# A change to a kernel

A Trainium2 kernel in raw Bass. Each change is traced through the code before it is run; then its result is given, and at the end why.

## The inputs

From the reference program:

~~~python
kernel_name = 'mk_adj_resnorm_d4_adj_r2_8dc669'
~~~

The reference program's inputs, by name, type and shape:

~~~text
x: float32 [32, 256, 256]
adj: float32 [32, 256, 256]
nodemask: bool [32, 256]
L0_gnn_W: float32 [256, 512]
L1_gnn_W1: float32 [256, 256]
L1_gnn_b1: float32 [256]
L1_gnn_W2: float32 [256, 256]
L1_gnn_b2: float32 [256]
L1_gnn_W3: float32 [256, 256]
L1_gnn_b3: float32 [256]
L2_gnn_W_qkv: float32 [256, 1536]
L2_gnn_W_out: float32 [512, 256]
L2_gnn_b_out: float32 [256]
L3_gnn_W_qk: float32 [128, 256]
L3_gnn_W_v: float32 [256, 256]
~~~

## The kernel

This version passes the check below. Parts that the changes do not touch are left out, as marked.

~~~python
from contextlib import ExitStack
import numpy as np
import concourse.bass as bass
from concourse import mybir
F32 = mybir.dt.float32
F32R = mybir.dt.float32r
ALU = mybir.AluOpType
ACT = mybir.ActivationFunctionType
AX = mybir.AxisListType
def graph_blocks_kernel(nc, x_d, adj_d, nodemask, xT_d, adjT_d, w0_d, w123_d, L1_b1, L1_b2, L1_b3, wqkv_d, wout_d,
                        L2_bout, w3_d, out):
    G, N, F = out.shape
    P = 128
    NT = N // P
    FT = F // P
    D = 64
    HEADS = wout_d.shape[0] * wout_d.shape[1] // D
    PAIRS = HEADS // 2
    INNER = HEADS * D
    LN_EPS, DEG_EPS = 1e-5, 1e-6
    MIX = 0.33
    ADJS = 4
    QK_SCALE = D ** -0.5
    BIG = 2.0 ** 100
    L3C = 2 * D + F
    HALF = 16
# ... lines 27 to 29 left out
    with ctx:
        def sb(name, shape, dt=F32):
            return ctx.enter_context(nc.sbuf_tensor(name, shape, dt))
        def sem(name):
            return ctx.enter_context(nc.semaphore(name))
        def sems(name, n=2):
            return [sem(f"{name}_{i}") for i in range(n)]
# ... lines 37 to 47 left out
        w0 = [sb(f"w0_{s}", [P, FT, 2 * F], F32R) for s in "hl"]
# ... lines 49 to 109 left out
        early_sup, early_hidT = ([o[:, 2 * i:2 * i + 2] for o in oT] for i in range(2))
        def fT_of(g):
            return x3T if g == 1 else fT
        def sup_of(g):
            return early_sup if g == 1 else sup
        def hid_of(g):
            return x3_pre if g == 1 else hid
        def hidT_of(g):
            return early_hidT if g == 1 else hidT
        bn = sb("bn", [P, 4, NT, 6])
        mv = sb("mv", [P, 4, NT, 2])
        rstd = sb("rstd", [P, 4, NT])
        psum = ctx.enter_context(nc.psum_tensor("psum", [P, 8, 512], F32))
        SUP0 = 0
        SELF = 2
        AGG = 3
        X1T = 2
        GCN = 5
        X2T = 3
        VALUES = 6
        Y = 4
        X3T = 4
        PROJ3 = 0
        ADJK = 4
        GATE_ROW = 5
        GATE_COL = 5
        SUP = (5, 4, 1)
        HID = (1, 5)
        QK = (3, 6, 1, 0)
        SCORES = (2, 6, 4, 0)
        PROBT = ((6, 1), (7, 6), (2, 3), (5, 0))
        PV = (6, 7, 1, 0)
        MASK = 0
        def bank(n):
            return psum[:, n]
        def bank2(n):
            return psum[:, n:n + 2]
        def halves(ap):
            return ap.rearrange("p (a b) -> p a b", a=2)
        dma_w0, dma_w123 = sems("dma_w0"), sems("dma_w123", 3)
        (dma_mask, dma_w3, dma_wqkv, dma_wout, dma_biases) = (
            sem(n) for n in ("dma_mask", "dma_w3", "dma_wqkv", "dma_wout", "dma_biases"))
        dma_x, dma_adj, dma_mask_row, dma_out = (sems(n) for n in ("dma_x", "dma_adj", "dma_mask_row", "dma_out"))
        dma_xT, dma_adjT = sems("dma_xT"), sems("dma_adjT")
        pool_const, pool_ident = sem("pool_const"), sem("pool_ident")
        pool_var, pool_rstd = sems("pool_var", 4), sems("pool_rstd", 4)
        (pe_mask, pe_w0, pe_w3, pe_xT, pe_adjT, pe_sup0, pe_self, pe_agg, pe_x1T, pe_gcn, pe_x2T, pe_v,
         pe_qk, pe_scores, pe_probT, pe_pv, pe_y, pe_x3T, pe_proj3, pe_adjk, pe_gate_row, pe_gate_col) = (
            sem(n) for n in ("pe_mask", "pe_w0", "pe_w3", "pe_xT", "pe_adjT", "pe_sup0", "pe_self", "pe_agg",
                             "pe_x1T", "pe_gcn", "pe_x2T", "pe_v", "pe_qk", "pe_scores", "pe_probT", "pe_pv",
                             "pe_y", "pe_x3T", "pe_proj3", "pe_adjk", "pe_gate_row", "pe_gate_col"))
        pe_sup, pe_hid = sems("pe_sup", 3), sems("pe_hid")
        (act_w, act_mask, act_mask_fp, act_xT, act_adjT, act_deg, act_exp_adj, act_minus_big, act_sup0, act_self,
         act_x1T, act_x2T, act_v, act_qk, act_exp, act_probT, act_oT, act_x3T, act_qkv3, act_gate_exp,
         act_gate_col) = (
# ... lines 165 to 180 left out
        def once(g):
            return min(g + 1, G)
        def nth(g, p):
            return min(PAIRS * g + p + 1, PAIRS * G)
        def nth2(g, p, i):
            return min(2 * (PAIRS * g + p) + i + 1, 2 * PAIRS * G)
        def live(g):
            return 0 <= g < G
        def loaded(g):
            return 16 * (g // 2 + 1)
        def reuse(eng, semaphore, n):
            if n > 0:
                eng.wait_ge(semaphore, n)
        W0, W1, W2, W3TH, W_QKV, W_OUT, W_LAST = 1, 3, 4, 5, 6, 8, 9
        BIAS_DMAS = 4
        FIRST, LAST = 5, G + 1
# ... lines 197 to 199 left out
            def fetch(dst, src, g, semaphore):
                sp.dma_start(dst[:, g % 2], src[bass.ds(g, 1)].rearrange("g p n f -> (g p) n f")) \
                    .then_inc(semaphore[g % 2], 16)
            def load_x(g):
                fetch(xT_sb, xT_d, g, dma_xT)
            def load_adjT(g):
                fetch(adjT_sb, adjT_d, g, dma_adjT)
            def load_adj(g):
                fetch(adj_sb, adj_d, g, dma_adj)
            def load_nodes(g):
                fetch(x_sb, x_d, g, dma_x)
                sp.dma_start(mask_row[:, g % 2], nodemask[bass.ds(g, 1)].broadcast_to([P, N])) \
                    .then_inc(dma_mask_row[g % 2], 16)
            def load_rest(g):
                load_adjT(g)
                load_adj(g)
                load_nodes(g)
# ... lines 217 to 226 left out
            def store(g):
                b = g % 2
                sp.wait_ge(dve_y, once(g))
                sp.dma_start(out_d[bass.ds(g, 1)].rearrange("g p n f -> (g p) n f"), y_sb[:, b]) \
                    .then_inc(dma_out[b], 16)
            sp.dma_start(mask_all_u8[:, :], nodemask).then_inc(dma_mask, 16)
            load_x(0)
            def load_w0(half):
                sp.dma_start(w0_raw[:, :, (1 - half) * F:(2 - half) * F], w0_d[half]).then_inc(dma_w0[half], 16)
            def load_w123(i):
                sp.dma_start(w123_raw[:, i], w123_d[i]).then_inc(dma_w123[i], 16)
# ... lines 238 to 286 left out
            def slot(s):
                norm_rstd(3, s - 4)
                norm_rstd(1, s)
                norm_rstd(2, s - 2)
                norm_rstd(0, s + 1)
            def first_graphs():
                norm_rstd(0, 0)
                norm_rstd(0, 1)
                norm_rstd(1, 0)
                norm_rstd(0, 2)
                norm_rstd(1, 1)
                norm_rstd(1, 2)
                norm_rstd(2, 0)
                norm_rstd(0, 3)
                norm_rstd(2, 1)
                norm_rstd(1, 3)
                norm_rstd(0, 4)
                norm_rstd(3, 0)
                norm_rstd(1, 4)
                norm_rstd(2, 2)
                norm_rstd(0, 5)
            def last_graphs():
                norm_rstd(3, G - 3)
                norm_rstd(2, G - 1)
                norm_rstd(3, G - 2)
                norm_rstd(3, G - 1)
# ... lines 313 to 317 left out
        def _(act):
            def copy(dst, src, scale=1.0):
                return nc.scalar.activation(dst, src, ACT.Copy, scale=scale)
            def weight_hi(dst, src):
                return copy(dst, src).then_inc(act_w, 1)
            def w0_hi(half):
                act.wait_ge(dma_w0[half], 16)
                cols = slice((1 - half) * F, (2 - half) * F)
                weight_hi(w0[0][:, :, cols], w0_raw[:, :, cols])
            def w123_hi(i):
                act.wait_ge(dma_w123[i], 16)
                weight_hi(w123[0][:, i], w123_raw[:, i])
            def wqkv_hi(k):
                act.wait_ge(dma_wqkv, 16)
                weight_hi(wqkv[0][:, k].rearrange("p i (h d) -> p i h d", d=D),
                          wqkv_raw[:, k].rearrange("p (h i d) -> p i h d", i=3, d=D))
            def wout_hi():
                act.wait_ge(dma_wout, 16)
                weight_hi(wout[0][:, :, :], wout_raw[:, :, :])
            def w3_hi():
                act.wait_ge(dma_w3, 16)
                weight_hi(w3[0][:, :, :], w3_raw[:, :, :])
            def masks():
                act.wait_ge(dma_mask, 16)
                copy(mask_all[:, :], mask_all_u8[:, :]).then_inc(act_mask_fp, 1)
                act.wait_ge(pe_mask, 1)
                copy(mask_col[:, :, :], bank(MASK)[:, 0:NT * G].rearrange("p (t g) -> p t g", t=NT))
                copy(big_col[:, :, :], bank(MASK)[:, 0:NT * G].rearrange("p (t g) -> p t g", t=NT), scale=BIG) \
                    .then_inc(act_mask, 1)
            def x_hi(g):
                if not live(g):
                    return
                act.wait_ge(dma_xT[g % 2], loaded(g))
                copy(fT_of(g)[0][:, :, :], xT_sb[:, g % 2]).then_inc(act_xT, 1)
            def adj_hi(g):
                if not live(g):
                    return
                act.wait_ge(dma_adjT[g % 2], loaded(g))
                copy(adjT[0][:, g % ADJS], adjT_sb[:, g % 2]).then_inc(act_adjT, 1)
            def degrees(g):
                if not live(g):
                    return
                act.wait_ge(dma_adj[g % 2], loaded(g))
                reuse(act, dve_rdeg, once(g - 1))
                for t in range(NT):
                    last = nc.scalar.activation(adj_junk[:, t], adj_sb[:, g % 2, t], ACT.Copy,
                                                accum_out=deg[:, t:t + 1])
                last.then_inc(act_deg, 1)
            def adj_exp(g):
                if not live(g):
                    return
                act.wait_ge(dma_adj[g % 2], loaded(g))
                reuse(act, dve_extra, once(g - 1))
                nc.scalar.activation(exp_adj[:, :, :], adj_sb[:, g % 2], ACT.Exp, scale=-1.0) \
                    .then_inc(act_exp_adj, 1)
            def mask_bias(g):
                if not live(g):
                    return
                act.wait_ge(dma_mask_row[g % 2], loaded(g))
                if g == 0:
                    act.wait_ge(act_mask, 1)
                for t in range(NT):
                    last = nc.scalar.activation(minus_big[:, g % 2, t], mask_row[:, g % 2], ACT.Copy,
                                                bias=-BIG, scale=big_col[:, t, g:g + 1])
                last.then_inc(act_minus_big, 1)
            def sup0_hi(g):
                if not live(g):
                    return
                if g == 1:
                    act.wait_ge(pe_sup0, once(g))
                elif g == 2:
                    act.wait_ge(pe_sup0, once(g))
                else:
                    reuse(act, pe_gcn, once(g - 1))
                    act.wait_ge(pe_sup0, once(g))
                copy(sup_of(g)[0][:, :, :], halves(bank(SUP0))).then_inc(act_sup0, 1)
            def self_copy(g):
                if not live(g):
                    return
                act.wait_ge(pe_self, once(g))
                reuse(act, dve_agg, once(g - 1))
                copy(self_part[:, :, :], halves(bank(SELF))).then_inc(act_self, 1)
            def x1_hi(g):
                if not live(g):
                    return
                act.wait_ge(pe_x1T, once(g))
                copy(fT_of(g)[0][:, :, :], halves(bank(X1T))).then_inc(act_x1T, 1)
            def sup_hi(layer, g):
                if not live(g):
                    return
                act.wait_ge(pe_sup[layer], once(g))
                copy(sup_of(g)[0][:, :, :], halves(bank(SUP[layer]))).then_inc(act_sup[layer], 1)
            def hidden(layer, g):
                if not live(g):
                    return
                if g == 0 and layer == 0:
                    act.wait_ge(dma_biases, 16 * BIAS_DMAS)
                act.wait_ge(pe_hid[layer], once(g))
                for h in range(FT):
                    last = nc.scalar.activation(hid_of(g)[:, h], bank(HID[layer])[:, h * N:(h + 1) * N], ACT.Relu,
                                                bias=(b1_col, b2_col)[layer][:, h:h + 1])
                last.then_inc(act_hid[layer], 1)
            def hidden_hi(layer, g):
                if not live(g):
                    return
                act.wait_ge(act_hid[layer], once(g))
                copy(hidT_of(g)[0][:, :, :], hid_of(g)[:, :, :]).then_inc(act_hid_hi[layer], 1)
            def x2_hi(g):
                if not live(g):
                    return
                act.wait_ge(pe_x2T, once(g))
                copy(x2T[0][:, :, :], halves(bank(X2T))).then_inc(act_x2T, 1)
            def values(g):
                if not live(g):
                    return
                act.wait_ge(pe_v, once(g))
                copy(v_sb[:, :, :], bank2(VALUES), scale=MIX).then_inc(act_v, 1)
            def qk_hi(g, p):
                if not live(g):
                    return
                act.wait_ge(pe_qk, nth(g, p))
                if p == 2:
                    act.wait_ge(pe_scores, nth(g, p - 2))
                copy(qkT[0][:, p % 2], halves(bank(QK[p]))).then_inc(act_qk, 1)
            def exps(g, p, i):
                if not live(g):
                    return
                act.wait_ge(dve_scores, nth2(g, p, i))
                for h in range(2):
                    last = nc.scalar.activation(prob[:, p % 2, i, h], prob[:, p % 2, i, h], ACT.Exp,
                                                bias=shift[:, p % 2, h, i:i + 1], scale=-1.0,
                                                accum_out=psum_exp[:, p % 2, h, i:i + 1])
                last.then_inc(act_exp, 1)
            def probs_t(g, p, h):
                if not live(g):
                    return
                act.wait_ge(pe_probT, nth2(g, p, h))
                copy(probT[:, p % 2, h], halves(bank(PROBT[p][h]))).then_inc(act_probT, 1)
            def out_hi(g, p):
                if not live(g):
                    return
                act.wait_ge(pe_pv, nth(g, p))
                copy(oT[0][:, p], bank(PV[p])[:, 0:N]).then_inc(act_oT, 1)
            def x3_hi(g):
                if not live(g):
                    return
                act.wait_ge(pe_x3T, once(g))
                copy(x3T[0][:, :, :], halves(bank(X3T))).then_inc(act_x3T, 1)
            def tail_qkv(g):
                if not live(g):
                    return
                act.wait_ge(pe_proj3, once(g))
                copy(qkv3[:, :, :], bank2(PROJ3)[:, :, 0:L3C]).then_inc(act_qkv3, 1)
            def gate_exps(g):
                if not live(g):
                    return
                act.wait_ge(dve_gate_shift, once(g))
                nc.scalar.activation(gate_exp[:, :], bank(GATE_ROW)[0:1, 0:N], ACT.Exp, bias=gate_shift[:, :],
                                     scale=-1.0, accum_out=gate_sum[:, :]).then_inc(act_gate_exp, 1)
            def gate_column(g):
                if not live(g):
                    return
                act.wait_ge(pe_gate_col, once(g))
                copy(gate_col[:, :], bank(GATE_COL)[:, 0:NT]).then_inc(act_gate_col, 1)
            def slot(s):
                probs_t(s - 3, 2, 0)
# ... lines 484 to 500 left out
                adj_exp(s)
                exps(s - 2, 1, 1)
                mask_bias(s - 1)
                adj_hi(s)
                sup_hi(2, s - 1)
                sup0_hi(s)
                values(s - 2)
                self_copy(s)
                qk_hi(s - 2, 3)
                gate_column(s - 4)
                probs_t(s - 2, 0, 0)
                probs_t(s - 2, 0, 1)
                probs_t(s - 2, 1, 0)
                probs_t(s - 2, 1, 1)
# ... lines 515 to 527 left out
            def first_graphs():
                x_hi(0)
                w0_hi(0)
                w0_hi(1)
                adj_hi(0)
                sup0_hi(0)
                x_hi(1)
                degrees(0)
                self_copy(0)
                mask_bias(0)
                adj_exp(0)
                adj_hi(1)
                w123_hi(0)
                w123_hi(1)
                sup0_hi(1)
# ... lines 543 to 562 left out
                mask_bias(1)
                sup_hi(0, 1)
                x2_hi(0)
                hidden(0, 1)
                hidden_hi(0, 1)
                sup0_hi(2)
                adj_exp(2)
                qk_hi(0, 0)
                qk_hi(0, 1)
                self_copy(2)
                sup_hi(1, 1)
                exps(0, 0, 0)
                exps(0, 0, 1)
                exps(0, 1, 0)
                exps(0, 1, 1)
                qk_hi(0, 2)
# ... lines 579 to 614 left out
                adj_exp(3)
                exps(1, 1, 0)
                hidden_hi(1, 2)
                degrees(3)
                degrees(4)
                exps(1, 1, 1)
                self_copy(3)
                sup_hi(2, 2)
                sup0_hi(3)
                values(1)
                qk_hi(1, 3)
                probs_t(1, 0, 0)
                probs_t(1, 0, 1)
                probs_t(1, 1, 0)
                probs_t(1, 1, 1)
                exps(1, 2, 0)
# ... lines 631 to 655 left out
                exps(2, 0, 1)
                exps(2, 1, 0)
                exps(2, 1, 1)
                qk_hi(2, 2)
                hidden(1, 3)
                hidden_hi(1, 3)
                self_copy(4)
                adj_exp(4)
                sup_hi(2, 3)
                mask_bias(3)
                sup0_hi(4)
                values(2)
                qk_hi(2, 3)
                gate_column(0)
                probs_t(2, 0, 0)
                probs_t(2, 0, 1)
                x2_hi(3)
                probs_t(2, 1, 0)
# ... lines 674 to 732 left out
        def _(dve):
            V_ = nc.vector
            def f32(ap):
                return ap.bitcast(F32)
            def lo(dst, src, hi_part):
                return V_.tensor_tensor(dst, src, f32(hi_part), ALU.subtract)
            def weight_lo(dst, src, hi_part, number, last=True):
                dve.wait_ge(act_w, number)
                step = lo(dst, src, hi_part)
                if last:
                    step.then_inc(dve_w, 1)
            def wqkv_lo(k):
                for i in range(3):
                    weight_lo(wqkv[1][:, k, i].rearrange("p (h d) -> p h d", d=D),
                              wqkv_raw[:, k].rearrange("p (h i d) -> p i h d", i=3, d=D)[:, i],
                              wqkv[0][:, k, i].rearrange("p (h d) -> p h d", d=D), W_QKV + k, last=i == 2)
            def w0_lo(half):
                cols = slice((1 - half) * F, (2 - half) * F)
                weight_lo(w0[1][:, :, cols], w0_raw[:, :, cols], w0[0][:, :, cols], W0 + half)
            def w123_lo(i):
                weight_lo(w123[1][:, i], w123_raw[:, i], w123[0][:, i], W1 + i)
            def wout_lo():
                weight_lo(wout[1][:, :, :], wout_raw[:, :, :], wout[0][:, :, :], W_OUT)
            def w3_lo():
                weight_lo(w3[1][:, :, :], w3_raw[:, :, :], w3[0][:, :, :], W_LAST)
            def norm_sums(k, src):
                for t in range(NT):
                    last = V_.bn_stats(out=bn[:, k, t], in_=src[:, t])
                last.then_inc(dve_bn[k], 1)
# ... lines 762 to 773 left out
            def norm_mean(k, g):
                if not live(g):
                    return
                dve.wait_ge(dve_bn[k], once(g))
                for t in range(NT):
                    last = V_.bn_aggr(out=mv[:, k, t], in_=bn[:, k, t])
                last.then_inc(dve_mv[k], 1)
            def norm_apply(k, g):
# ... lines 782 to 789 left out
                for t in range(NT):
                    last = V_.tensor_scalar(dst[:, t], src[:, t], mv[:, k, t, 0:1], rstd[:, k, t:t + 1],
                                            ALU.subtract, ALU.mult)
                last.then_inc(dve_y if k == 3 else dve_x[k], 1)
            def x_lo(g):
                if not live(g):
                    return
                dve.wait_ge(act_xT, once(g))
                lo(fT_of(g)[1][:, :, :], xT_sb[:, g % 2], fT_of(g)[0][:, :, :]).then_inc(dve_xT, 1)
            def adj_lo(g):
                if not live(g):
                    return
                dve.wait_ge(act_adjT, once(g))
                lo(adjT[1][:, g % ADJS], adjT_sb[:, g % 2], adjT[0][:, g % ADJS]).then_inc(dve_adjT, 1)
            def degrees(g):
                if not live(g):
                    return
                dve.wait_ge(act_deg, once(g))
                V_.tensor_scalar(rdeg[:, :], deg[:, :], DEG_EPS, None, ALU.max).then_inc(dve_deg, 1)
                dve.wait_ge(dve_deg, once(g))
                V_.reciprocal(rdeg[:, :], rdeg[:, :]).then_inc(dve_rdeg, 1)
            def adj_sum(g):
                if not live(g):
                    return
                dve.wait_ge(act_exp_adj, once(g))
                V_.tensor_tensor(exp_adj[:, :, :], exp_adj[:, :, :], adj_sb[:, g % 2], ALU.add) \
                    .then_inc(dve_adj_sum, 1)
# ... lines 817 to 827 left out
                                                   op0=ALU.mult, op1=ALU.mult)
                last.then_inc(dve_extra, 1)
            def sup0_lo(g):
                if not live(g):
                    return
                dve.wait_ge(act_sup0, once(g))
                lo(sup_of(g)[1][:, :, :], halves(bank(SUP0)), sup_of(g)[0][:, :, :]).then_inc(dve_sup0, 1)
            def aggregate(g):
                if not live(g):
                    return
                dve.wait_ge(pe_agg, once(g))
                dve.wait_ge(act_self, once(g))
                dve.wait_ge(dve_rdeg, once(g))
                for t in range(NT):
                    last = V_.scalar_tensor_tensor(out=x1_pre[:, t], in0=bank(AGG)[:, t * F:(t + 1) * F],
                                                   scalar=rdeg[:, t:t + 1], in1=self_part[:, t],
                                                   op0=ALU.mult, op1=ALU.add)
                last.then_inc(dve_agg, 1)
            def relu_residual(g):
                if not live(g):
                    return
                dve.wait_ge(dma_x[g % 2], loaded(g))
                dve.wait_ge(dve_agg, once(g))
                V_.scalar_tensor_tensor(out=x1_pre[:, :, :], in0=x1_pre[:, :, :], scalar=0.0, in1=x_sb[:, g % 2],
                                        op0=ALU.max, op1=ALU.add).then_inc(dve_x1_pre, 1)
            def bias_sum(dst, src, row):
                return V_.tensor_tensor(dst, src, row[:, :].unsqueeze(1).broadcast_to([P, NT, F]), ALU.add)
            def x1_bias(g):
                if not live(g):
                    return
                if g == 0:
                    dve.wait_ge(dma_biases, 16 * BIAS_DMAS)
                bias_sum(x1_b3[:, :, :], x1[:, :, :], b3_row).then_inc(dve_x1_b3, 1)
            def x2_bias(g):
                if not live(g):
                    return
                bias_sum(x2_bout[:, g % 2], x2[:, :, :], bout_row).then_inc(dve_x2_bout, 1)
            def x1_lo(g):
                if not live(g):
                    return
                dve.wait_ge(act_x1T, once(g))
                lo(fT_of(g)[1][:, :, :], halves(bank(X1T)), fT_of(g)[0][:, :, :]).then_inc(dve_x1T, 1)
            def sup_lo(layer, g):
                if not live(g):
                    return
                dve.wait_ge(act_sup[layer], once(g))
                lo(sup_of(g)[1][:, :, :], halves(bank(SUP[layer])), sup_of(g)[0][:, :, :]).then_inc(dve_sup[layer], 1)
            def hidden_lo(layer, g):
                if not live(g):
                    return
                dve.wait_ge(act_hid_hi[layer], once(g))
                lo(hidT_of(g)[1][:, :, :], hid_of(g)[:, :, :], hidT_of(g)[0][:, :, :]).then_inc(dve_hid[layer], 1)
            def gcn_out(g):
                if not live(g):
                    return
                dve.wait_ge(pe_gcn, once(g))
                V_.tensor_tensor(x2_pre[:, :, :], halves(bank(GCN)), x1_b3[:, :, :], ALU.add) \
                    .then_inc(dve_x2_pre, 1)
            def x2_lo(g):
                if not live(g):
                    return
                dve.wait_ge(act_x2T, once(g))
                lo(x2T[1][:, :, :], halves(bank(X2T)), x2T[0][:, :, :]).then_inc(dve_x2T, 1)
            def qk_lo(g, p):
                if not live(g):
                    return
                dve.wait_ge(act_qk, nth(g, p))
                lo(qkT[1][:, p % 2], halves(bank(QK[p])), qkT[0][:, p % 2]).then_inc(dve_qk, 1)
# ... lines 896 to 906 left out
            def recip_sums(g, p):
                if not live(g):
                    return
                dve.wait_ge(act_exp, nth2(g, p, 1))
                dve.wait_ge(act_exp, nth2(g, p, 0))
                V_.reciprocal(rsum[:, p % 2], psum_exp[:, p % 2]).then_inc(dve_rsum, 1)
# ... lines 913 to 922 left out
            def out_lo(g, p):
                if not live(g):
                    return
                dve.wait_ge(act_oT, nth(g, p))
                lo(oT[1][:, p], bank(PV[p])[:, 0:N], oT[0][:, p]).then_inc(dve_oT, 1)
            def attention_out(g):
                if not live(g):
                    return
                dve.wait_ge(pe_y, once(g))
                dve.wait_ge(dve_x2_bout, once(g))
                V_.tensor_tensor(x3_pre[:, :, :], halves(bank(Y)), x2_bout[:, g % 2], ALU.add) \
                    .then_inc(dve_x3_pre, 1)
            def x3_lo(g):
                if not live(g):
                    return
                dve.wait_ge(act_x3T, once(g))
                lo(x3T[1][:, :, :], halves(bank(X3T)), x3T[0][:, :, :]).then_inc(dve_x3T, 1)
# ... lines 940 to 956 left out
            def gate_maximum(g):
                if not live(g):
                    return
                dve.wait_ge(pe_gate_row, once(g))
                V_.tensor_reduce(gate_shift[:, :], bank(GATE_ROW)[0:1, 0:N], AX.X, ALU.min).then_inc(dve_gate_shift, 1)
# ... lines 962 to 1328 left out
        def _(pe):
            mm = nc.tensor.matmul
            HI, LO = 0, 1
            ALL = ((0, 0), (0, 1), (1, 0))
            LEFT_LATE = (((0, 0), (0, 1)), ((1, 0),))
            RIGHT_LATE = (((0, 0), (1, 0)), ((0, 1),))
            def product(dst, terms, passes=ALL, opens=True, closes=True):
                steps = [(left[a], right[b]) for left, right in terms for a, b in passes]
                for n, (left, right) in enumerate(steps):
                    last = mm(dst, left, right, start=opens and n == 0, stop=closes and n == len(steps) - 1)
                return last
            def cut(parts, *index):
                return [a[index] for a in parts]
            A = slice(None)
            def block_of(i, size=P):
                return slice(i * size, (i + 1) * size)
            def transpose_tiles(dst, src):
                for r in range(2):
                    for t in range(2):
                        last = nc.tensor.transpose(dst[:, r * N + t * P:r * N + (t + 1) * P],
                                                   src[:, t, block_of(r)], ident[:, :])
                return last
            def keep_busy(free_bank, count):
                for _ in range(count):
                    nc.tensor.transpose(bank(free_bank)[:, 0:P], ident[:, :], ident[:, :])
            def nodes_product(dst, left, right, part, late=LEFT_LATE):
                for t in range(NT):
                    last = product(dst[:, t * F:(t + 1) * F],
                                   [(cut(left, A, k, block_of(t)), cut(right, A, k)) for k in range(FT)],
                                   late[part], opens=part == HI and t == 0, closes=part == LO and t == NT - 1)
                return last
            def weights(g, number):
                if g == 0:
                    pe.wait_ge(dve_w, number)
            def mask_columns():
                pe.wait_ge(act_mask_fp, 1)
                for t in range(NT):
                    last = nc.tensor.transpose(bank(MASK)[:, t * G:(t + 1) * G], mask_all[:, block_of(t)],
                                               ident[0:G, 0:G])
                last.then_inc(pe_mask, 1)
            def support0(g, part):
                if not live(g):
                    return
                if part == HI:
                    weights(g, W0)
                    reuse(pe, act_oT, nth(g - 3, 3))
                    pe.wait_ge(act_xT, once(g))
                    reuse(pe, dve_oT, nth(g - 3, 3))
                else:
                    pe.wait_ge(dve_xT, once(g))
                last = nodes_product(bank(SUP0), fT_of(g), [w[:, :, F:2 * F] for w in w0], part)
                if part == LO:
                    last.then_inc(pe_sup0, 1)
            def self_product(g):
                if not live(g):
                    return
                weights(g, W0 + 1)
                if g == 2:
                    reuse(pe, act_x1T, once(g - 1))
                    reuse(pe, dve_x1T, once(g - 1))
                    pe.wait_ge(dve_xT, once(g))
                else:
                    pe.wait_ge(dve_xT, once(g))
                    reuse(pe, act_self, once(g - 1))
                for part in (HI, LO):
                    last = nodes_product(bank(SELF), fT_of(g), [w[:, :, 0:F] for w in w0], part)
                last.then_inc(pe_self, 1)
            def aggregate(g, part):
                if not live(g):
                    return
                if part == HI:
                    pe.wait_ge(act_sup0, once(g))
                    pe.wait_ge(dve_adjT, once(g))
                    pe.wait_ge(act_adjT, once(g))
                    reuse(pe, dve_scores, nth2(g - 2, 0, 1))
                else:
                    pe.wait_ge(dve_sup0, once(g))
                last = nodes_product(bank(AGG), [a[:, g % ADJS] for a in adjT], sup_of(g), part, RIGHT_LATE)
                if part == LO:
                    last.then_inc(pe_agg, 1)
            def x1_transpose(g):
                if not live(g):
                    return
                if g == 0:
                    pe.wait_ge(act_self, once(g + 1))
                    pe.wait_ge(dve_x[0], once(g))
                else:
                    pe.wait_ge(dve_x[0], once(g))
                transpose_tiles(bank(X1T), x1).then_inc(pe_x1T, 1)
            def support(layer, g, part):
                if not live(g):
                    return
                if part == HI:
                    weights(g, W1 + layer)
                    if layer == 2:
                        reuse(pe, dve_qk, nth(g - 1, layer))
                    if layer == 0:
                        pe.wait_ge(act_x1T, once(g))
                        reuse(pe, dve_x2_pre, once(g - 1))
                    if layer == 1:
                        pe.wait_ge(act_hid_hi[0], once(g))
                    if layer == 2:
                        pe.wait_ge(act_hid_hi[1], once(g))
                else:
                    if layer == 0:
                        pe.wait_ge(dve_x1T, once(g))
                    if layer == 1:
                        pe.wait_ge(dve_hid[0], once(g))
                    if layer == 2:
                        pe.wait_ge(dve_hid[1], once(g))
                last = nodes_product(bank(SUP[layer]), hidT_of(g) if layer else fT_of(g), [w[:, layer] for w in w123], part)
                if part == LO:
                    last.then_inc(pe_sup[layer], 1)
            def hidden(layer, g, part):
                if not live(g):
                    return
                if part == HI:
                    pe.wait_ge(act_sup[layer], once(g))
                    pe.wait_ge(dve_adjT, once(g))
                    if layer == 0:
                        reuse(pe, act_qkv3, once(g - 3))
                else:
                    pe.wait_ge(dve_sup[layer], once(g))
                last = nodes_product(bank(HID[layer]), sup_of(g), [a[:, g % ADJS] for a in adjT], part)
                if part == LO:
                    last.then_inc(pe_hid[layer], 1)
            def gcn_out(g, part):
                if not live(g):
                    return
                if part == HI:
                    pe.wait_ge(act_sup[2], once(g))
                else:
                    pe.wait_ge(dve_sup[2], once(g))
                last = nodes_product(bank(GCN), [a[:, g % ADJS] for a in adjT], sup_of(g), part, RIGHT_LATE)
                if part == LO:
                    last.then_inc(pe_gcn, 1)
            def x2_transpose(g):
                if not live(g):
                    return
                pe.wait_ge(dve_x[1], once(g))
                transpose_tiles(bank(X2T), x2).then_inc(pe_x2T, 1)
            def values(g, part):
                if not live(g):
                    return
                if part == HI:
                    weights(g, W_QKV + 1)
                    if g == 31:
                        pe.wait_ge(act_probT, nth2(g, 1, 1))
                        pe.wait_ge(act_x2T, once(g))
                    else:
                        pe.wait_ge(act_x2T, once(g))
                        pe.wait_ge(dve_scores, nth2(g, 1, 1))
                else:
                    pe.wait_ge(dve_x2T, once(g))
                for t in range(NT):
                    last = product(bank(VALUES + t), [(cut(x2T, A, k, block_of(t)), cut(wqkv, A, k, 2)) for k in range(FT)],
                                   LEFT_LATE[part], opens=part == HI, closes=part == LO)
                if part == LO:
                    last.then_inc(pe_v, 1)
            def qk(g, p):
                if not live(g):
                    return
                weights(g, W_QKV + 1)
                if (p, g) == (2, 31):
                    reuse(pe, act_qkv3, once(g - 2))
                    pe.wait_ge(dve_x2T, once(g))
                else:
                    pe.wait_ge(dve_x2T, once(g))
                    if p == 1:
                        reuse(pe, dve_oT, nth(g - 1, p - 1))
                    if p == 2:
                        reuse(pe, act_oT, nth(g - 1, p))
                        reuse(pe, dve_oT, nth(g - 1, p))
                    if p == 0:
                        pe.wait_ge(act_x2T, once(g))
                for i in range(2):
                    last = product(bank(QK[p])[:, i * N:(i + 1) * N],
                                   [(cut(wqkv, A, k, i, block_of(p)), cut(x2T, A, k)) for k in range(FT)])
                last.then_inc(pe_qk, 1)
            def scores(g, p):
                if not live(g):
                    return
                if (p, g) == (0, 0):
                    pe.wait_ge(act_self, once(g + 2))
                    pe.wait_ge(dve_qk, nth(g, 0))
                else:
# ... lines 1515 to 1519 left out
                    if p == 3:
                        pe.wait_ge(act_probT, nth2(g, p - 3, 1))
                    if p == 2:
                        reuse(pe, act_gate_col, once(g - 2))
# ... lines 1524 to 1532 left out
            def probs_t(g, p, h):
                if not live(g):
                    return
                if (p, h, g) == (0, 0, 31):
                    pe.wait_ge(dve_prob, nth2(g, 0, 0))
                else:
                    pe.wait_ge(dve_prob, nth2(g, p, h))
                    if p == 1 and h == 1:
                        pe.wait_ge(act_probT, nth2(g, p - 1, 0))
                    if p == 2 and h == 1:
                        pe.wait_ge(act_qk, nth(g + 1, p - 2))
                        pe.wait_ge(dve_qk, nth(g + 1, p - 2))
                    if p == 0 and h == 0:
                        pe.wait_ge(act_v, once(g))
                    if p == 3 and h == 1:
                        reuse(pe, act_qkv3, once(g - 1))
                transpose_tiles(bank(PROBT[p][h]), prob[:, p % 2, :, h]).then_inc(pe_probT, 1)
            def attend(g, p):
                if not live(g):
                    return
                if (p, g) == (2, 30):
                    pe.wait_ge(act_qk, nth(g + 1, 2))
                    pe.wait_ge(act_probT, nth2(g, 2, 1))
                    pe.wait_ge(act_probT, nth2(g, 2, 0))
                    pe.wait_ge(dve_qk, nth(g + 1, 2))
                    pe.wait_ge(act_v, once(g))
# ... lines 1559 to 1571 left out
            def project_out(g, part):
                if not live(g):
                    return
                if part == HI:
                    weights(g, W_OUT)
                    pe.wait_ge(dve_oT, nth(g, 2))
                    pe.wait_ge(dve_oT, nth(g, 1))
                    pe.wait_ge(dve_oT, nth(g, 0))
                else:
                    pe.wait_ge(dve_oT, nth(g, 3))
                for t in range(NT):
                    last = product(bank(Y)[:, t * F:(t + 1) * F],
                                   [(cut(oT, A, p, block_of(t)), cut(wout, A, p)) for p in ((0, 1, 2), (3,))[part]],
                                   opens=part == HI and t == 0, closes=part == LO and t == NT - 1)
                if part == LO:
                    last.then_inc(pe_y, 1)
            def x3_transpose(g):
                if not live(g):
                    return
                pe.wait_ge(dve_scores, nth2(g + 1, 2, 1))
                pe.wait_ge(dve_x[2], once(g))
                transpose_tiles(bank(X3T), x3).then_inc(pe_x3T, 1)
            def tail_project(g, part):
                if not live(g):
                    return
                if part == HI:
                    weights(g, W_LAST)
                    pe.wait_ge(act_x3T, once(g))
                    pe.wait_ge(dve_scores, nth2(g + 1, 3, 1))
                else:
                    pe.wait_ge(dve_x3T, once(g))
                for t in range(NT):
                    last = product(bank(PROJ3 + t)[:, 0:L3C],
                                   [(cut(x3T, A, k, block_of(t)), cut(w3, A, k)) for k in range(FT)],
                                   LEFT_LATE[part], opens=part == HI, closes=part == LO)
                if part == LO:
                    last.then_inc(pe_proj3, 1)
# ... lines 1609 to 1629 left out
            def gate_column(g):
                if not live(g):
                    return
                pe.wait_ge(dve_gate_prob, once(g))
                pe.wait_ge(act_gate_exp, once(g))
                pe.wait_ge(dve_x2_pre, once(g + 3))
                for t in range(NT):
                    last = nc.tensor.transpose(bank(GATE_COL)[:, t:t + 1], gate_prob[:, block_of(t)], one[:, :])
                last.then_inc(pe_gate_col, 1)
            def slot(s):
# ... lines 1640 to 1648 left out
                attend(s - 4, 2)
                attend(s - 4, 3)
                gate_row(s - 5)
                support(1, s - 2, HI)
                support(1, s - 2, LO)
                qk(s - 3, 2)
                support0(s - 1, HI)
                hidden(1, s - 2, HI)
                hidden(1, s - 2, LO)
                support0(s - 1, LO)
                self_product(s - 1)
                project_out(s - 4, HI)
                project_out(s - 4, LO)
                support(2, s - 2, HI)
                support(2, s - 2, LO)
                values(s - 3, HI)
                gcn_out(s - 2, HI)
# ... lines 1666 to 1683 left out
                tail_project(s - 4, HI)
                support(0, s - 1, HI)
                support(0, s - 1, LO)
                tail_project(s - 4, LO)
                qk(s - 2, 1)
            def first_graphs():
                support0(0, HI)
                support0(0, LO)
                self_product(0)
                aggregate(0, HI)
                aggregate(0, LO)
                support0(1, HI)
                support0(1, LO)
                self_product(1)
                keep_busy(7, 4)
                aggregate(1, HI)
                x1_transpose(0)
                keep_busy(7, 3)
                support(0, 0, HI)
                support(0, 0, LO)
# ... lines 1704 to 1707 left out
                support(1, 0, HI)
                support(1, 0, LO)
                keep_busy(7, 4)
                hidden(1, 0, HI)
                hidden(1, 0, LO)
                x1_transpose(1)
                support0(2, HI)
                support(2, 0, HI)
                support(2, 0, LO)
                keep_busy(7, 3)
                gcn_out(0, HI)
                gcn_out(0, LO)
                support0(2, LO)
                self_product(2)
                support(0, 1, HI)
                support(0, 1, LO)
                x2_transpose(0)
                hidden(0, 1, HI)
                hidden(0, 1, LO)
                qk(0, 0)
# ... lines 1728 to 1768 left out
                support(1, 2, HI)
                support(1, 2, LO)
                qk(1, 2)
                hidden(1, 2, HI)
                hidden(1, 2, LO)
                project_out(0, HI)
                support0(3, HI)
                project_out(0, LO)
                self_product(3)
                support(2, 2, HI)
                support(2, 2, LO)
                values(1, HI)
                gcn_out(2, HI)
                support0(3, LO)
                gcn_out(2, LO)
                values(1, LO)
                aggregate(3, HI)
                aggregate(3, LO)
                qk(1, 3)
                probs_t(1, 0, 0)
# ... lines 1789 to 1904 left out
_INS = ["x", "adj", "nodemask", "xT", "adjT", "w0", "w123", "L1_gnn_b1", "L1_gnn_b2", "L1_gnn_b3", "wqkv", "wout",
        "L2_gnn_b_out", "w3"]
def kernel(**inputs):
# ... lines 1908 to 1911 left out
    def by_partition(a):
        return a.reshape(a.shape[:-2] + (-1, 128, a.shape[-1])).swapaxes(-3, -2)
# ... lines 1914 to 1917 left out
    w0 = inputs["L0_gnn_W"]
# ... lines 1919 to 1925 left out
    for name in _INS:
        a = _np.ascontiguousarray(inputs[name])
        arrays[f"in_{name}"] = a
        args.append(nc.dram_tensor(f"in_{name}", a.shape, _mybir.dt.from_np(a.dtype), kind="ExternalInput").ap())
    args.append(nc.dram_tensor("out_0", out_shape, F32, kind="ExternalOutput").ap())
# ... lines 1931 to 1934 left out
~~~

## The check

Each version is built for the chip and then run in the instruction-level simulator with its race detector on. The run must end, and the outputs must be finite and agree with the reference within bounds. A version can fail by a data race, a semaphore race, a deadlock, NaN or inf, wrong values, a read of memory that it has not written, or a refusal by the build. The simulator fills memory that was never written with NaN and refuses most reads of bytes that still belong to an earlier tile. The race detector takes semaphore waits and drains, with what follows from them, as order. Queue order serves between TensorE's matmuls and transposes, except in the row-tile case below; on another engine it does not order a compute instruction's write after an earlier compute instruction's read, whatever the distance. It also counts as data races, when nothing orders them, two engines on one PSUM bank and 32-partition quadrant, reads included; two matmuls from different row tiles of one tiling mode into one bank and quadrant; and two Pool instructions in which different Q7 cores both read or both write the same 16 partitions, the cores being counted from each operand's start partition. A wait on an engine's compute instruction covers its earlier compute instructions. Most reads of SBUF or PSUM bytes last written under another tensor's name are refused, padding included.

## Change 1, to the kernel above

~~~diff
--- before.py
+++ after.py
@@ -120,8 +120,8 @@
         mv = sb("mv", [P, 4, NT, 2])
         rstd = sb("rstd", [P, 4, NT])
         psum = ctx.enter_context(nc.psum_tensor("psum", [P, 8, 512], F32))
-        SUP0 = 0
-        SELF = 2
+        FRONT = (0, 2)
+        OWN, SUPPORT = 0, 1
         AGG = 3
         X1T = 2
         GCN = 5
@@ -144,6 +144,8 @@
             return psum[:, n]
         def bank2(n):
             return psum[:, n:n + 2]
+        def front(part):
+            return psum[:, FRONT[0]:FRONT[1] + 1:FRONT[1] - FRONT[0], part * F:(part + 1) * F]
         def halves(ap):
             return ap.rearrange("p (a b) -> p a b", a=2)
         dma_w0, dma_w123 = sems("dma_w0"), sems("dma_w123", 3)
@@ -153,9 +155,9 @@
         dma_xT, dma_adjT = sems("dma_xT"), sems("dma_adjT")
         pool_const, pool_ident = sem("pool_const"), sem("pool_ident")
         pool_var, pool_rstd = sems("pool_var", 4), sems("pool_rstd", 4)
-        (pe_mask, pe_w0, pe_w3, pe_xT, pe_adjT, pe_sup0, pe_self, pe_agg, pe_x1T, pe_gcn, pe_x2T, pe_v,
+        (pe_mask, pe_w0, pe_w3, pe_xT, pe_adjT, pe_front, pe_agg, pe_x1T, pe_gcn, pe_x2T, pe_v,
          pe_qk, pe_scores, pe_probT, pe_pv, pe_y, pe_x3T, pe_proj3, pe_adjk, pe_gate_row, pe_gate_col) = (
-            sem(n) for n in ("pe_mask", "pe_w0", "pe_w3", "pe_xT", "pe_adjT", "pe_sup0", "pe_self", "pe_agg",
+            sem(n) for n in ("pe_mask", "pe_w0", "pe_w3", "pe_xT", "pe_adjT", "pe_front", "pe_agg",
                              "pe_x1T", "pe_gcn", "pe_x2T", "pe_v", "pe_qk", "pe_scores", "pe_probT", "pe_pv",
                              "pe_y", "pe_x3T", "pe_proj3", "pe_adjk", "pe_gate_row", "pe_gate_col"))
         pe_sup, pe_hid = sems("pe_sup", 3), sems("pe_hid")
@@ -384,19 +386,19 @@
                 if not live(g):
                     return
                 if g == 1:
-                    act.wait_ge(pe_sup0, once(g))
+                    act.wait_ge(pe_front, once(g))
                 elif g == 2:
-                    act.wait_ge(pe_sup0, once(g))
+                    act.wait_ge(pe_front, once(g))
                 else:
                     reuse(act, pe_gcn, once(g - 1))
-                    act.wait_ge(pe_sup0, once(g))
-                copy(sup_of(g)[0][:, :, :], halves(bank(SUP0))).then_inc(act_sup0, 1)
+                    act.wait_ge(pe_front, once(g))
+                copy(sup_of(g)[0][:, :, :], front(SUPPORT)).then_inc(act_sup0, 1)
             def self_copy(g):
                 if not live(g):
                     return
-                act.wait_ge(pe_self, once(g))
+                act.wait_ge(pe_front, once(g))
                 reuse(act, dve_agg, once(g - 1))
-                copy(self_part[:, :, :], halves(bank(SELF))).then_inc(act_self, 1)
+                copy(self_part[:, :, :], front(OWN)).then_inc(act_self, 1)
             def x1_hi(g):
                 if not live(g):
                     return
@@ -831,7 +833,7 @@
                 if not live(g):
                     return
                 dve.wait_ge(act_sup0, once(g))
-                lo(sup_of(g)[1][:, :, :], halves(bank(SUP0)), sup_of(g)[0][:, :, :]).then_inc(dve_sup0, 1)
+                lo(sup_of(g)[1][:, :, :], front(SUPPORT), sup_of(g)[0][:, :, :]).then_inc(dve_sup0, 1)
             def aggregate(g):
                 if not live(g):
                     return
@@ -1366,33 +1368,27 @@
                     last = nc.tensor.transpose(bank(MASK)[:, t * G:(t + 1) * G], mask_all[:, block_of(t)],
                                                ident[0:G, 0:G])
                 last.then_inc(pe_mask, 1)
-            def support0(g, part):
+            def front_product(g, part):
                 if not live(g):
                     return
                 if part == HI:
-                    weights(g, W0)
+                    weights(g, W0 + 1)
                     reuse(pe, act_oT, nth(g - 3, 3))
                     pe.wait_ge(act_xT, once(g))
                     reuse(pe, dve_oT, nth(g - 3, 3))
+                    reuse(pe, act_self, once(g - 1))
+                    reuse(pe, dve_scores, nth2(g - 2, 0, 1))
+                    if g == 2:
+                        reuse(pe, act_x1T, once(g - 1))
+                        reuse(pe, dve_x1T, once(g - 1))
                 else:
                     pe.wait_ge(dve_xT, once(g))
-                last = nodes_product(bank(SUP0), fT_of(g), [w[:, :, F:2 * F] for w in w0], part)
+                x = fT_of(g)
+                for t in range(NT):
+                    last = product(bank(FRONT[t]), [(cut(x, A, k, block_of(t)), cut(w0, A, k)) for k in range(FT)],
+                                   LEFT_LATE[part], opens=part == HI, closes=part == LO)
                 if part == LO:
-                    last.then_inc(pe_sup0, 1)
-            def self_product(g):
-                if not live(g):
-                    return
-                weights(g, W0 + 1)
-                if g == 2:
-                    reuse(pe, act_x1T, once(g - 1))
-                    reuse(pe, dve_x1T, once(g - 1))
-                    pe.wait_ge(dve_xT, once(g))
-                else:
-                    pe.wait_ge(dve_xT, once(g))
-                    reuse(pe, act_self, once(g - 1))
-                for part in (HI, LO):
-                    last = nodes_product(bank(SELF), fT_of(g), [w[:, :, 0:F] for w in w0], part)
-                last.then_inc(pe_self, 1)
+                    last.then_inc(pe_front, 1)
             def aggregate(g, part):
                 if not live(g):
                     return
@@ -1501,6 +1497,8 @@
                         reuse(pe, dve_oT, nth(g - 1, p))
                     if p == 0:
                         pe.wait_ge(act_x2T, once(g))
+                    if p == 3:
+                        pe.wait_ge(act_self, once(g + 2))
                 for i in range(2):
                     last = product(bank(QK[p])[:, i * N:(i + 1) * N],
                                    [(cut(wqkv, A, k, i, block_of(p)), cut(x2T, A, k)) for k in range(FT)])
@@ -1652,11 +1650,10 @@
                 support(1, s - 2, HI)
                 support(1, s - 2, LO)
                 qk(s - 3, 2)
-                support0(s - 1, HI)
+                front_product(s - 1, HI)
                 hidden(1, s - 2, HI)
                 hidden(1, s - 2, LO)
-                support0(s - 1, LO)
-                self_product(s - 1)
+                front_product(s - 1, LO)
                 project_out(s - 4, HI)
                 project_out(s - 4, LO)
                 support(2, s - 2, HI)
@@ -1687,14 +1684,12 @@
                 tail_project(s - 4, LO)
                 qk(s - 2, 1)
             def first_graphs():
-                support0(0, HI)
-                support0(0, LO)
-                self_product(0)
+                front_product(0, HI)
+                front_product(0, LO)
                 aggregate(0, HI)
                 aggregate(0, LO)
-                support0(1, HI)
-                support0(1, LO)
-                self_product(1)
+                front_product(1, HI)
+                front_product(1, LO)
                 keep_busy(7, 4)
                 aggregate(1, HI)
                 x1_transpose(0)
@@ -1711,14 +1706,13 @@
                 hidden(1, 0, HI)
                 hidden(1, 0, LO)
                 x1_transpose(1)
-                support0(2, HI)
+                front_product(2, HI)
                 support(2, 0, HI)
                 support(2, 0, LO)
                 keep_busy(7, 3)
                 gcn_out(0, HI)
                 gcn_out(0, LO)
-                support0(2, LO)
-                self_product(2)
+                front_product(2, LO)
                 support(0, 1, HI)
                 support(0, 1, LO)
                 x2_transpose(0)
@@ -1772,14 +1766,13 @@
                 hidden(1, 2, HI)
                 hidden(1, 2, LO)
                 project_out(0, HI)
-                support0(3, HI)
+                front_product(3, HI)
                 project_out(0, LO)
-                self_product(3)
                 support(2, 2, HI)
                 support(2, 2, LO)
                 values(1, HI)
                 gcn_out(2, HI)
-                support0(3, LO)
+                front_product(3, LO)
                 gcn_out(2, LO)
                 values(1, LO)
                 aggregate(3, HI)
~~~

### Trace

1. The hunks, in order.
- Constants: `SUP0 = 0` and `SELF = 2` become `FRONT = (0, 2)`, `OWN, SUPPORT = 0, 1`.
- `front(part)`: a PSUM view of banks 0 and 2, columns `part * F:(part + 1) * F`.
- Semaphores: `pe_sup0` and `pe_self` become one, `pe_front`.
- ACT: `sup0_hi` reads `front(SUPPORT)` and `self_copy` reads `front(OWN)`; both wait on `pe_front`.
- DVE: `sup0_lo` reads `front(SUPPORT)`.
- PE: `support0` and `self_product` merge into `front_product(g, part)`, with the added wait `dve_scores` at `nth2(g - 2, 0, 1)`.
- `qk`: p == 3 also waits `act_self` at `once(g + 2)`.
- PE `slot` and `first_graphs`: calls replaced; graph 3's product now ends after `gcn_out(2, HI)`.

2. Shapes. QK and PV use `0:N` and halves of 512-column banks, so F = N = 256 fits `halves(...)` against [P, 2, 256] tiles. `psum[:, 0:3:2, part * F:(part + 1) * F]` selects banks 0 and 2, 256 columns each: [P, 2, 256]. The product takes `cut(w0, A, k)`, [P, 512], into `bank(FRONT[t])`, 512 fp32, exactly one bank. The Trainium skill's PSUM page allows 512 output columns in one bank. Strided ACT and DVE reads along the free dimension are legal, since dim 0 is still the partitions.

3. Content. `w0_lo(0)` fills columns F:2F (support) and `w0_lo(1)` fills 0:F (own), by `cols = slice((1 - half) * F, (2 - half) * F)`. The product waits `weights(g, W0 + 1)`, that is dve_w >= 2, so both halves are there. Bank 0 holds node block t = 0 and bank 2 holds t = 1, own columns first. `front(OWN)` and `front(SUPPORT)` match. Each bank opens its group once at HI (`opens=part == HI`, only n == 0 starts) and closes at LO. The product's values are right.

4. Open groups. Between HI and LO, do other matmuls start in banks 0 or 2? In `slot` only `hidden(1, ...)`, bank 5, lies between. For graph 2: `support(2, 0)` in bank 1, `keep_busy(7, 3)`, `gcn_out(0)` in bank 5. For graph 3: banks 4, 1, 6, 7 and 5. No bits are cleared.

5. Readers, graph 0. Before the change, `self_copy` read bank 2 and `sup0_lo` read bank 0, so ACT and DVE were on different banks. Now both read banks 0 and 2, on all partitions. Is there an order between them?
ACT's printed order is `sup0_hi(0)`, `x_hi(1)`, `degrees(0)`, `self_copy(0)`.
`sup0_hi(0)` increments act_sup0 to 1. DVE's `sup0_lo(0)` waits only `act_sup0, once(g)` = 1 and then reads `front(SUPPORT)`.
On ACT, `x_hi(1)` waits dma_xT[1] >= 16. `degrees(0)` waits dma_adj[0] >= 16, and its reuse count once(-1) = 0 is skipped. `self_copy(0)` waits pe_front >= 1 and, with once(-1) = 0, skips dve_agg. None of these follows dve_sup0.

6. The other direction: does `sup0_lo(0)` follow `self_copy(0)`? Its own wait is met by `sup0_hi(0)`, which is earlier on ACT than `self_copy(0)`. act_self is waited on by DVE's `aggregate`, after pe_agg, which needs `pe.wait_ge(dve_sup0, once(g))`, so that wait is later than `sup0_lo(0)`. DVE's list for the first graphs is left out; only a DVE wait on a later ACT product, such as w123's, placed ahead of `sup0_lo(0)` could order them, and no printed line gives it. The two reads are unordered on two banks and four quadrants. The Trainium skill's PSUM page says reads against reads by two engines in one bank and quadrant collide, even at disjoint columns. The check counts it.

7. The same in the slots. ACT runs `sup0_hi(s)`, `values(s - 2)`, `self_copy(s)`. `values` waits pe_v and `self_copy(s)` waits dve_agg at once(s - 1), graph s - 1's aggregate; neither names dve_sup0 of graph s. The pair recurs there, by the printed waits.

8. Deadlock, graph 2. `front_product(2, HI)` evaluates `nth2(0, 0, 1)` = 2, which is positive, so PE waits dve_scores >= 2. For graphs 0 and 1 the counts are -14 and -6 and are skipped. The first scores come from `scores(0, 0)`, which waits `act_self` at once(2) = 3 and dve_qk >= 1. act_self = 3 needs `self_copy(2)`, which needs pe_front >= 3 from `front_product(2, LO)`, behind this wait on PE. Also `qk(0, 0)` is printed after `front_product(2, LO)`, and `qk_hi(0, 0)` stands behind `sup0_hi(2)` on ACT. dve_scores stays below 2: a cycle, certain once graph 2 is reached.

9. Deadlock, graph 3, separately. ACT prints `self_copy(3)`, then `sup_hi(2, 2)`. `self_copy(3)` waits pe_front >= 4, from `front_product(3, LO)`. On PE that follows `gcn_out(2, HI)`, which waits act_sup[2] >= 3, incremented by `sup_hi(2, 2)`. This is a second cycle, later than the first.

10. Remaining places. `front_product(1, HI)` overwrites banks 0 and 2 after act_self >= 1, and `aggregate(0, LO)` ahead of it on PE waited dve_sup0 >= 1, so graph 0's readers are done. `x1_transpose(0)` writes bank 2 after act_self >= 2 and dve_x[0] >= 1. `sup0_lo(1)` now also reads bank 2 and act_self does not cover it; whether dve_x[0] does depends on the left-out DVE order. The `qk` p == 3 wait protects bank 0 from `self_copy(g + 2)`, but the kernel does not get that far.

11. Weighing. The product's values and the shapes hold. The pair of step 5 is met in graph 0, where ACT and DVE read banks 0 and 2 with no order between them. The cycles of steps 8 and 9 are certain, but begin at graphs 2 and 3, after graph 0's reads have been made. The forecast is a data race from the PSUM bank conflict between `self_copy` and `sup0_lo`, with the deadlock at `front_product(2, HI)` as the alternative should the conflict not be the first thing reported.

Verdict before the run: it fails with a data race (chance of passing: 2 in 100).

### Result

The version failed with a data race.

~~~text
PsumBankConflict: PSUM bank conflict (core 0): DVE READ(psum) and the earlier Activation READ(psum) both use PSUM bank 0, partitions 0-31, and nothing orders them: the earlier instruction is Activation instruction #12 and engine DVE is only synchronized with Activation instructions through #8.
Prior Instruction I-1047 : ACT Activation wait:S[pe_front]>=1 out=[dt.float32@self_part_set:[[512, 128], [1, 512]]] in=[dt.float32@psum_set:[[4096, 128], [1024, 2], [1, 256]], 0, 1, 0] func=ActivationFunctionType.Copy  update:S[act_self]++1
Current Instruction I-4480 : DVE TensorTensor wait:S[act_sup0]>=1 out=[dt.float32r@sup_l_set:[[512, 128], [1, 512]]] in=[dt.float32@psum_set+256:[[4096, 128], [1024, 2], [1, 256]], dt.float32@sup_h_set:[[512, 128], [1, 512]]] op=AluOpType.subtract  update:S[dve_sup0]++1
~~~

## Trying a fix

Step 5 found it: Activation #12 is `self_copy(0)`, DVE's synchronization through #8 ends at `sup0_hi(0)`, and both reads include bank 0. Own reads must precede `act_sup0`. Steps 8 and 9 need acyclic waits; step 10's wider reads also need protection from `x1_transpose(0)` and `scores(0, 0)`.

~~~diff
--- before.py
+++ after.py
@@ -145,6 +145,9 @@
         def bank2(n):
             return psum[:, n:n + 2]
-        def front(part):
-            return psum[:, FRONT[0]:FRONT[1] + 1:FRONT[1] - FRONT[0], part * F:(part + 1) * F]
+        def front_banks(g):
+            return (0, 6) if g == 1 else FRONT
+        def front(part, g):
+            low, high = front_banks(g)
+            return psum[:, low:high + 1:high - low, part * F:(part + 1) * F]
         def halves(ap):
             return ap.rearrange("p (a b) -> p a b", a=2)
@@ -386,4 +389,5 @@
                 if not live(g):
                     return
+                self_copy(g)
                 if g == 1:
                     act.wait_ge(pe_front, once(g))
@@ -393,11 +397,13 @@
                     reuse(act, pe_gcn, once(g - 1))
                     act.wait_ge(pe_front, once(g))
-                copy(sup_of(g)[0][:, :, :], front(SUPPORT)).then_inc(act_sup0, 1)
+                copy(sup_of(g)[0][:, :, :], front(SUPPORT, g)).then_inc(act_sup0, 1)
+            copied = set()
             def self_copy(g):
-                if not live(g):
-                    return
+                if not live(g) or g in copied:
+                    return
+                copied.add(g)
                 act.wait_ge(pe_front, once(g))
                 reuse(act, dve_agg, once(g - 1))
-                copy(self_part[:, :, :], front(OWN)).then_inc(act_self, 1)
+                copy(self_part[:, :, :], front(OWN, g)).then_inc(act_self, 1)
             def x1_hi(g):
                 if not live(g):
@@ -830,9 +836,11 @@
                                                    op0=ALU.mult, op1=ALU.mult)
                 last.then_inc(dve_extra, 1)
+            split = set()
             def sup0_lo(g):
-                if not live(g):
-                    return
+                if not live(g) or g in split:
+                    return
+                split.add(g)
                 dve.wait_ge(act_sup0, once(g))
-                lo(sup_of(g)[1][:, :, :], front(SUPPORT), sup_of(g)[0][:, :, :]).then_inc(dve_sup0, 1)
+                lo(sup_of(g)[1][:, :, :], front(SUPPORT, g), sup_of(g)[0][:, :, :]).then_inc(dve_sup0, 1)
             def aggregate(g):
                 if not live(g):
@@ -894,4 +902,6 @@
                 if not live(g):
                     return
+                if (g, p) == (0, 0):
+                    sup0_lo(2)
                 dve.wait_ge(act_qk, nth(g, p))
                 lo(qkT[1][:, p % 2], halves(bank(QK[p])), qkT[0][:, p % 2]).then_inc(dve_qk, 1)
@@ -1378,5 +1388,6 @@
                     reuse(pe, dve_oT, nth(g - 3, 3))
                     reuse(pe, act_self, once(g - 1))
-                    reuse(pe, dve_scores, nth2(g - 2, 0, 1))
+                    if g > 2:
+                        reuse(pe, dve_scores, nth2(g - 2, 0, 1))
                     if g == 2:
                         reuse(pe, act_x1T, once(g - 1))
@@ -1386,5 +1397,5 @@
                 x = fT_of(g)
                 for t in range(NT):
-                    last = product(bank(FRONT[t]), [(cut(x, A, k, block_of(t)), cut(w0, A, k)) for k in range(FT)],
+                    last = product(bank(front_banks(g)[t]), [(cut(x, A, k, block_of(t)), cut(w0, A, k)) for k in range(FT)],
                                    LEFT_LATE[part], opens=part == HI, closes=part == LO)
                 if part == LO:
@@ -1707,5 +1718,4 @@
                 hidden(1, 0, LO)
                 x1_transpose(1)
-                front_product(2, HI)
                 support(2, 0, HI)
                 support(2, 0, LO)
@@ -1713,4 +1723,5 @@
                 gcn_out(0, HI)
                 gcn_out(0, LO)
+                front_product(2, HI)
                 front_product(2, LO)
                 support(0, 1, HI)
@@ -1767,11 +1778,11 @@
                 hidden(1, 2, LO)
                 project_out(0, HI)
+                project_out(0, LO)
                 front_product(3, HI)
-                project_out(0, LO)
+                front_product(3, LO)
                 support(2, 2, HI)
                 support(2, 2, LO)
                 values(1, HI)
                 gcn_out(2, HI)
-                front_product(3, LO)
                 gcn_out(2, LO)
                 values(1, LO)
~~~

Every `self_copy` now precedes its `sup0_hi`, so `act_sup0` covers both ACT reads. Graph 1 uses bank 6 instead of 2, a call in `qk_lo(0, 0)` makes sure that `sup0_lo(2)` stands before `scores(0, 0)`, and graphs 2 and 3 finish at the old own-product spots without the cyclic waits. Left-out DVE order is the main risk: `aggregate(0)` must precede `sup0_lo(1)`, and later score reads must not need `hidden(1, s - 2)`. Chance of passing: 74 in 100.

The patched version passed the check.

The passing run confirms the patch as a whole, not any hunk alone; it was not run on a chip. It cures the fault: each `sup0_lo(g)` follows both ACT reads. Where `self_copy(g)` used to stand after `sup0_hi(g)` on ACT, `sup0_hi(g)` now also waits behind `dve_agg` for graph g - 1, if there is one; graphs 3 and 4 already had that order. In graphs 2 and 3 no other PE work now stands between HI and LO. Whether bank 6 and the early `sup0_lo(2)` are needed rests on left-out DVE order, so both stay precautions.

## Why change 1 failed

Before the change the support product was in bank 0 and the self product in bank 2, so `self_copy` and `sup0_lo` of one graph never shared a bank.

The deciding rule is the check's: two engines on one PSUM bank and quadrant need an order, reads included.

A chip would be harmed when the two reads overlap: the Trainium skill's page on PSUM reports that a ScalarE read with a VectorE read of one bank and quadrant raised an error on every execute and mostly returned wrong data.

The trace in hindsight. The forecast was right. Steps 5 and 6 decided it. The message settles step 6's doubt about the left-out DVE list: no earlier DVE wait reached `self_copy(0)`. Step 7's recurrence rests on left-out DVE slot lines, and step 10's doubt about `sup0_lo(1)` on left-out order; no run settled either, and in the patched version graph 1 no longer uses bank 2.

The cycles of steps 8 and 9 follow from the kernel's waits, but no run reached them. The patched version has neither: graph 2 skips the `dve_scores` wait, and `front_product(3, LO)` now stands before `support(2, 2, HI)` on PE, so `self_copy(3)` can run ahead of `sup_hi(2, 2)`.

To carry over. When a change regroups matmul outputs so that two consumers on different engines read the same PSUM banks, check that a wait or a drain, directly or through others, orders those two reads: disjoint columns do not separate them within one bank and quadrant.
